# A change to a kernel

A Trainium2 kernel in raw Bass. Each change is traced through the code before it is run; then its result is given, and at the end why.

## The inputs

From the reference program:

~~~python
kernel_name = 'mk_prb_d1_jaxref_r8_7db5b9'
~~~

The reference program's inputs, by name, type and shape:

~~~text
L0_attn_hidden_states: float32 [16, 256, 256]
L0_attn_w_dkv: float32 [128, 256]
L0_attn_w_q: float32 [256, 256]
L0_attn_w_uk: float32 [256, 128]
L0_attn_w_uv: float32 [256, 128]
L0_attn_w_o: float32 [256, 256]
L0_ffn_gate_w: float32 [16, 256]
L0_ffn_expert_gate_up: float32 [16, 352, 256]
L0_ffn_expert_down: float32 [16, 256, 176]
L0_ffn_shared_gate_up: float32 [1408, 256]
L0_ffn_shared_down: float32 [256, 704]
L0_ffn_shared_gate_vec: float32 [1, 256]
~~~

## The kernel

This version passes the check below. Parts that the changes do not touch are left out, as marked.

~~~python
import itertools
from contextlib import ExitStack
import numpy as np
import concourse.bass as bass
from concourse import mybir
F32 = mybir.dt.float32
F16 = mybir.dt.float16
BF16 = mybir.dt.bfloat16
U32 = mybir.dt.uint32
I32 = mybir.dt.int32
ALU = mybir.AluOpType
ACT = mybir.ActivationFunctionType
AX_X = mybir.AxisListType.X
P = 128
B, S, H = 16, 256, 256
TOK = B * S
HEADS, HD, KV = 16, 16, 128
E, TOPK, I, SI = 16, 4, 176, 704
KC = H // P
GT = 512
NG = TOK // GT
TT = GT // P
BG = GT // S
NF = -(-SI // P)
TILES = TOK // P
SLOT_TILES = (TOK * TOPK + E * (P - 1)) // P
PRE = 1
U = 4
SLOT_TILES = -(-SLOT_TILES // U) * U
NR = E + 1
# ... lines 31 to 35 left out
HALF = P // 2
assert P < I <= P + HALF and SI == (NF - 1) * P + HALF
FW = 2 * KC * P + H
W_F = E * EW
W_Q = W_F + NF * FW
W_DKV = W_Q + KC * H
W_UKV = W_DKV + KC * KV
W_O = W_UKV + 2 * H
W_R = W_O + KC * H
RPAD = 32
# ... lines 46 to 50 left out
XS, WS = 16.0, 256.0
XW = XS * WS
# ... lines 53 to 57 left out
QT = S // P
STEPS = 6
# ... lines 60 to 62 left out
BANK_N, BANK_T, BANK_O, BANK_X = (0, 1), (2, 3), (4, 5), (6, 7)
# ... lines 64 to 68 left out
def key_unit(u):
    a, k = divmod(u, 6)
    if k < 2:
        return 1, 1 - k, [4 * a + j for j in range(4)]
    return 0, 1 - k % 2, [4 * a + 2 * ((k - 1) // 2 % 2) + j for j in range(2)]
def build(nc, x, wall, ident, mask, maskt, auxq, auxk, iota, tri, tids, jrow, out):
    x_v = x.rearrange("(g t p) h -> g p t h", p=P, t=TT)
    xb_v = x.rearrange("(n t p) h -> n p t h", p=P, t=QT)
# ... lines 77 to 79 left out
    base_d = nc.dram_tensor("base_d", (B, P, QT * H), F32, kind="Internal").ap()
# ... lines 81 to 83 left out
    with ExitStack() as ctx:
        def sb(name, shape, dt=F32):
            return ctx.enter_context(nc.sbuf_tensor(name, shape, dt))
        def sem(name):
            return ctx.enter_context(nc.semaphore(name))
        bank = [ctx.enter_context(nc.psum_tensor(f"bank{i}", [P, 512], F32)) for i in range(8)]
        bank16 = [b[:, :].bitcast(F16) for b in bank]
        whi = sb("whi", [P, W_ALL], F16)
        wlo = sb("wlo", [P, W_ALL], F16)
        xhi = sb("xhi", [P, KC, TOK], F16)
        xlo = sb("xlo", [P, KC, TOK], F16)
        idf = sb("idf", [P, P])
        idh = sb("idh", [P, P], F16)
# ... lines 97 to 111 left out
        def view(at, shape, dt=F32):
            n = int(np.prod(shape))
            n32 = n if dt in (F32, I32, U32) else n // 2
            v = arena[:, at:at + n32]
            if dt != F32:
                v = v.bitcast(dt)
            names = "abcd"[:len(shape)]
            if len(shape) > 1:
                v = v.rearrange(f"p ({' '.join(names)}) -> p {' '.join(names)}", **dict(zip(names[1:], shape[1:])))
            return v, at + n32
# ... lines 122 to 137 left out
        eq, a = view(a, [TILES, E, TOPK], F16)
        msk, a = view(a, [TILES, E], F16)
# ... lines 140 to 143 left out
        pre, a = view(a, [2, (TILES + 1) * E], F16)
# ... lines 145 to 156 left out
        xres, a = view(0, [QT, H])
        base, a = view(a, [QT, H])
        qT, a = view(a, [NBUF, 8, S], F16)
        kT, a = view(a, [NBUF, 8, S], F16)
        qhl, a = view(a, [2, 2 * S], F16)
        khl, a = view(a, [2, 2 * S], F16)
# ... lines 163 to 172 stand in the diff
        m16, a = view(a, [2, QT, 8], F16)
        mT, a = view(a, [2, QT * P], F16)
# ... lines 175 to 181 stand in the diff
        a = 11280
        xgh, a = view(a, [2, KC * P], F16)
        xgl, a = view(a, [2, KC * P], F16)
        sg, a = view(a, [2, I])
        hth, a = view(a, [2, 2 * P], F16)
        htl, a = view(a, [2, 2 * P], F16)
# ... lines 188 to 190 left out
        hhi, a = view(a, [3, GT], F16)
        hlo, a = view(a, [3, GT], F16)
# ... lines 193 to 218 left out
        te_step = sem("te_step")
        pos_ps = sem("pos_ps")
        place_done = sem("place_done")
# ... lines 222 to 227 left out
        xres_in = sem("xres_in")
        c_ps = sem("c_ps")
        chi_done = sem("chi_done")
        clo_done = sem("clo_done")
        k_ps = sem("k_ps")
        khi_done = sem("khi_done")
        klo_done = sem("klo_done")
        q_ps = sem("q_ps")
        qhi_done = sem("qhi_done")
        qlo_done = sem("qlo_done")
# ... lines 238 to 241 left out
        v_ps = sem("v_ps")
        v_done = sem("v_done")
# ... lines 244 to 246 left out
        mt_ps = sem("mt_ps")
        mt_done = sem("mt_done")
        m_in = [sem(f"m_in{i}") for i in range(2)]
        t_ps = sem("t_ps")
# ... lines 251 to 257 stand in the diff
        base_done = sem("base_done")
        bs_done = sem("bs_done")
        xg_in = [sem(f"xg_in{i}") for i in range(U)]
        tx_ps = sem("tx_ps")
# ... lines 262 to 284 left out
        block = ctx.enter_context(nc.Block())
        def cols(off, n, m):
            return whi[:, off + n * m:off + (n + 1) * m], wlo[:, off + n * m:off + (n + 1) * m]
        def link(eng, sem_, base_, ins, n):
# ... lines 289 to 295 stand in the diff
            def take(i, u, k):
                n = i * U + u - k
                r = i if u >= k else i - 1
                if steps[k] is None or (isinstance(i, int) and not 0 <= n < SLOT_TILES):
# ... lines 300 to 304 left out
            with eng.Fori(1, last) as i:
# ... lines 306 to 308 left out
            for u in range(3):
                for k in range(4):
                    take(last, u, k)
        @block.sync
        def _(sp):
# ... lines 314 to 318 left out
            for dst, src in ((idf[:, :], ident), (maskf[:, :], mask), (masktf[:, :], maskt), (iot[:, :], iota),
                             (trif[:, :], tri), (tid[:, :], tids), (jr[0:1, :], jrow)):
                sp.dma_start(dst, src).then_inc(const_in, 16)
            for n, (c, m) in enumerate(SMALL):
# ... lines 323 to 336 left out
            for n, (c, m) in enumerate(SHARED):
# ... lines 338 to 342 left out
            sp.wait_ge(place_done, 2)
            sp.dma_start(xres, xb_v[0]).then_inc(xres_in, 16)
# ... lines 345 to 348 left out
            def planes_out(m, w, hl, planes, done):
                for c, p in enumerate(planes):
# ... lines 351 to 353 left out
                    sp.dma_start(dst[64 * e:64 * e + 48, m % NBUF],
                                 qk_d[m % 2, w, :, :, :, e].rearrange("c d i t -> (c d) i t")).then_inc(landed, 16)
            def peaks_in(n, a):
                sp.wait_ge(mt_done, 2 * n + a + 1)
# ... lines 358 to 367 stand in the diff
                    planes_out(m, 1, khl, (0, 1, 0), k_out)
                    if m >= NBUF:
                        sp.wait_ge(t_ps, 12 * (m - NBUF) + 12)
# ... lines 371 to 373 left out
                    sp.wait_ge(qlo_done, m + 1)
                    planes_out(m, 0, qhl, (0, 0, 1), q_out)
                if 0 <= n < B:
                    peaks_in(n, 0)
# ... lines 378 to 388 stand in the diff
                sp.dma_start(yout[:, g % 3].rearrange("p (b t) h -> p b (t h)", b=BG), base_v[g]).then_inc(base_in[g % 3], 16)
            for g in range(3):
                base_load(g)
            with sp.Fori(0, SLOT_TILES // U) as i:
# ... lines 393 to 404 left out
        def _(pool):
            nc.gpsimd.memset(ids[:, :], 0).then_inc(zero_done, 1)
            def weights_lo(count, u, c, m):
                pool.wait_ge(whi_done, count)
                nc.gpsimd.tensor_tensor(wlo[:, c], stage[u][:, 0:m], whi[:, c], ALU.subtract).then_inc(wlo_done, 1)
# ... lines 410 to 416 left out
            for n, (c, m) in enumerate(SHARED):
                weights_lo(n + 3 + E, n % 2, slice(c, c + m), m)
            pool.wait_ge(wlo_done, 2 + E + len(SHARED))
            nc.gpsimd.tensor_copy(whi[HALF:, W_Q - H:W_Q], wlo[HALF:, W_Q - H:W_Q]).then_inc(pair_done, 1)
            pool.wait_ge(pair_done, E + 1)
            pool.wait_ge(place_done, 2)
# ... lines 423 to 436 left out
            with pool.Fori(2, TILES // 2 + 1) as i:
                scatter(i)
            width = E
# ... lines 440 to 447 stand in the diff
            for i in range(2):
                pool.wait_ge(scat[i], 64 * TILES // 2)
            nc.gpsimd.dma_start(ids[:, :], ids_d.rearrange("(p j) a -> p (j a)", p=P)).then_inc(ids_in, 16)
            pool.wait_ge(ids_in, 16)
            pool.wait_ge(xs_done, 16 * NG + 16)
            with pool.Fori(0, SLOT_TILES // U) as i:
# ... lines 454 to 460 left out
            for u in range(U):
                pool.wait_ge(ys_done[u], 16 * SLOT_TILES // U + 16)
# ... lines 463 to 472 left out
        def _(act):
            def weights_hi(count, u, c, m):
                act.wait_ge(w_in[u], count)
                nc.scalar.activation(whi[:, c], stage[u][:, 0:m], ACT.Copy, scale=WS)
                nc.scalar.activation(stage[u][:, 0:m], stage[u][:, 0:m], ACT.Copy, scale=WS).then_inc(whi_done, 1)
            for n, (c, m) in enumerate(SMALL):
                act.wait_ge(w_in[n], 16)
                nc.scalar.activation(whi[:, c:c + m], stage[n][:, 0:m], ACT.Copy, scale=WS).then_inc(whi_done, 1)
            with act.Fori(0, NG) as g:
                for c in range(KC):
                    act.wait_ge(xt_ps, g * KC + c + 1)
                    nc.scalar.activation(xhi[:, c, bass.ds(g * GT, GT)], bank[c][:, :], ACT.Copy, scale=XS)\
# ... lines 485 to 487 left out
            for n, (c, m) in enumerate(SHARED):
                if n == 1:
                    act.wait_ge(top_done, NG)
                    nc.scalar.activation(e4, d4, ACT.Exp, scale=1.0 / XW)
                    nc.scalar.activation(tz, zs[:, :, 0], ACT.Tanh, scale=0.5 / XW).then_inc(e4_done, 1)
                weights_hi(16 * (2 + NG + n // 2), n % 2, slice(c, c + m), m)
            def exps(tu):
                act.wait_ge(t_ps, tu + 1)
                if tu >= 4:
                    act.wait_ge(pv_ps, (tu - 4) // 2 + 1)
                nc.scalar.activation(prob[:, tu % 4], bank[BANK_T[tu % 2]][:, :], ACT.Exp, scale=1.0 / SC).then_inc(exp_done, 1)
            def peaks(n, a):
# ... lines 500 to 546 stand in the diff
            def silu(n, u):
                act.wait_ge(gu_ps, n + 1)
                nc.scalar.activation(sg[:, u % 2], bank[2 + u % 2][:, 0:I], ACT.Silu, scale=1.0 / XW).then_inc(sg_done, 1)
            def inner_hi(n, u):
                act.wait_ge(th_ps, n + 1)
                nc.scalar.activation(hth[:, u % 2], bank[4 + u % 2][:, 0:2 * P], ACT.Copy).then_inc(hth_done, 1)
            def rows_out(n, u, rounds):
# ... lines 554 to 557 left out
                nc.scalar.activation(yb[:, u], bank[6][:, 0:H], ACT.Copy, scale=1.0 / XW).then_inc(y_done[0], 1)
            steps = (rows_hi, silu, inner_hi, rows_out)
            expert_rounds(act, steps)
            def shared_silu(i):
                f = i % NF
                rows = slice(0, P if f < NF - 1 else HALF)
# ... lines 564 to 566 left out
                nc.scalar.activation(sgs[rows, i % 2], bank[2 * (i % 2)][rows, :], ACT.Silu, scale=1.0 / XW)\
                  .then_inc(silu_done, 1)
            def shared_hi(i):
                f = i % NF
                rows = slice(0, P if f < NF - 1 else HALF)
# ... lines 572 to 574 left out
                if f == NF - 1:
                    nc.scalar.activation(hhi[HALF:, i % 3], hf[rows, i % 2], ACT.Copy)
                nc.scalar.activation(hhi[rows, i % 3], hf[rows, i % 2], ACT.Copy).then_inc(fhi_done, 1)
# ... lines 578 to 583 left out
        def _(dve):
            V = nc.vector
            def norm(g):
                dve.wait_ge(x_in, g * 16 + 16)
                for t in range(TT):
                    last = V.bn_stats(stats[:, t], xin[:, t])
                last.then_inc(stat_done, 1)
                dve.wait_ge(stat_done, g + 1)
                V.memset(nwt, 0.0)
                for t in range(TT):
                    last = V.bn_aggr(mv[:, t], stats[:, t])
                last.then_inc(ln_stat, 1)
# ... lines 596 to 610 left out
                for t in range(TT):
                    V.tensor_scalar(xn[:, t], xin[:, t], mv[:, t, 0:1], rstd[:, t:t + 1],
                                    ALU.subtract, ALU.mult).then_inc(xn_done, 1)
            STEPS = 4
            def top(g):
# ... lines 616 to 625 left out
                for t in range(TT):
                    last = V.max(mx8[:, t], lg[:, t, 0:E])
# ... lines 628 to 631 left out
                for t in range(TT):
                    last = V.max_index(ix8[:, t], mx8[:, t], lg[:, t, 0:E])
                step(last)
                step(V.tensor_copy(ixf, ix8))
                for t in range(TT):
                    last = V.tensor_tensor(eq[:, bass.ds(g * TT + t, 1)].rearrange("p a e k -> p (a e) k"),
# ... lines 638 to 644 left out
            def rows_turned_lo(g):
                for c in range(KC):
                    dve.wait_ge(xhi_done, g * KC + c + 1)
                    V.scalar_tensor_tensor(xlo[:, c, bass.ds(g * GT, GT)], bank[c][:, :], XS, xhi[:, c, bass.ds(g * GT, GT)],
                                           ALU.mult, ALU.subtract).then_inc(xlo_done, 1)
# ... lines 650 to 679 left out
            with nc.allow_low_precision("counts up to 32"):
                step(V.tensor_copy(pre[:, 0, E:], mskf))
                for d in (1, 2, 4, 8, 16):
                    n = d * E
                    V.tensor_copy(pre[:, 1 - src, 0:n + E], pre[:, src, 0:n + E])
                    ins = V.tensor_tensor(pre[:, 1 - src, n + E:], pre[:, src, n + E:], pre[:, src, E:-n], ALU.add)
# ... lines 686 to 691 left out
            step(V.tensor_reduce(s4, e4, AX_X, ALU.add))
            step(V.reciprocal(r4, s4))
            V.tensor_tensor(cw4[:, :, :], e4, r4.rearrange("p (t a) -> p t a", a=1).broadcast_to([P, TILES, TOPK]), ALU.mult)
            V.tensor_scalar(sgate[:, :], tz, 1.0, 0.5 / XW, ALU.add, ALU.mult)
            dve.wait_ge(pos_ps, 1)
            step(V.tensor_scalar(nti, bank[1][:, 0:E], float(P - 1), None, ALU.add))
# ... lines 698 to 700 left out
            for d in (1, 2, 4, 8):
                step(V.tensor_tensor(b_[:, E:2 * E], a_[:, E:2 * E], a_[:, E - d:2 * E - d], ALU.add))
# ... lines 703 to 705 left out
            step(V.scalar_tensor_tensor(slf, first.rearrange("p (a e) -> p a e", a=1).broadcast_to([P, TILES, E]), float(P),
                                        bank[0][:, :].rearrange("p (t e) -> p t e", e=E), ALU.mult, ALU.add))
            step(V.tensor_tensor(prod.rearrange("p t (e k) -> p t e k", k=TOPK).rearrange("p t e k -> p (t e) k"),
                                 eq.rearrange("p t e k -> p (t e) k"),
                                 slf.rearrange("p t (e a) -> p (t e) a", a=1).broadcast_to([P, TILES * E, TOPK]), ALU.mult))
            step(V.tensor_reduce(slk.rearrange("p (t k) -> p t k", k=TOPK),
                                 prod.rearrange("p t (e k) -> p t k e", k=TOPK), AX_X, ALU.add))
# ... lines 713 to 715 left out
            step(V.tensor_scalar(ti, slot[:, :], P.bit_length() - 1, None, ALU.logical_shift_right))
            step(V.tensor_copy(slk, ti))
            V.scalar_tensor_tensor(place[:, :], pf, float(SLOT_TILES), slk, ALU.mult, ALU.add).then_inc(place_done, 1)
# ... lines 719 to 731 stand in the diff
                dve.wait_ge(s_ps, gu + 1)
                i = pairs[0] - 4 * a
                V.tensor_reduce(nm[:, a, qt, e, i:i + len(pairs)],
                                bank[BANK_N[gu % 2]][:, :].rearrange("p (h k) -> p h k", k=nk * P),
                                AX_X, ALU.max, negate=True).then_inc(max_done, 1)
            def peaks16(n, a):
# ... lines 738 to 752 stand in the diff
            for g, n, s in supersteps():
                m = n + 1
                for pos in range(2):
                    gu = 2 * g + pos
                    if 0 <= gu < 12 * B:
# ... lines 758 to 789 stand in the diff
                                       ALU.subtract).then_inc(xgl_done, 1)
            def inner(n, u):
                dve.wait_ge(sg_done, n + 1)
                V.scalar_tensor_tensor(hx[:, u % 2, 0:I], bank[2 + u % 2][:, I:2 * I], XS / XW, sg[:, u % 2],
                                       ALU.mult, ALU.mult)
                V.scalar_tensor_tensor(hx[:, u % 2, P + HALF:I + HALF], bank[2 + u % 2][:, I + P:2 * I], XS / XW,
                                       sg[:, u % 2, P:I], ALU.mult, ALU.mult).then_inc(h_done, 1)
            def inner_lo(n, u):
                dve.wait_ge(hth_done, n + 1)
                V.scalar_tensor_tensor(htl[:, u % 2], bank[4 + u % 2][:, 0:2 * P], 1.0, hth[:, u % 2], ALU.mult,
                                       ALU.subtract).then_inc(htl_done, 1)
            def rows_out(n, u, rounds):
# ... lines 802 to 805 left out
                V.tensor_scalar(yb[:, u], bank[7][:, 0:H], 1.0 / XW, None, ALU.mult).then_inc(y_done[1], 1)
            expert_rounds(dve, (rows_lo, inner, inner_lo, rows_out))
            def shared_mul(i):
                f = i % NF
                dve.wait_ge(silu_done, i + 1)
                if f < NF - 1:
                    dve.wait_ge(u_ps, i // NF * (NF - 1) + f + 1)
                    rows, up = slice(0, P), bank[2 * (i % 2) + 1][:, :]
                else:
                    rows, up = slice(0, HALF), bank[2 * (i % 2)][HALF:, :]
                if i >= 2:
                    dve.wait_ge(flo_done, i - 1)
                V.scalar_tensor_tensor(hf[rows, i % 2], up, XS / XW, sgs[rows, i % 2],
                                       ALU.mult, ALU.mult).then_inc(f_done, 1)
            def shared_lo(i):
                rows = slice(0, P if i % NF < NF - 1 else HALF)
# ... lines 822 to 824 left out
                V.tensor_tensor(hlo[rows, i % 3], hf[rows, i % 2], hhi[rows, i % 3], ALU.subtract).then_inc(flo_done, 1)
# ... lines 826 to 834 left out
            def tokens_out(g, t):
# ... lines 836 to 838 left out
                V.scalar_tensor_tensor(yout[:, g % 3, t], d, sgate[:, g * TT + t:g * TT + t + 1], yout[:, g % 3, t],
                                       ALU.mult, ALU.add).then_inc(tok_done, 1)
# ... lines 841 to 854 left out
        def _(pe):
            mm = nc.tensor.matmul
            def three(dst, pairs, start=True, stop=True, **more):
                n = 0
                for (lh, ll), (rh, rl) in pairs:
                    for a, b in ((lh, rh), (lh, rl), (ll, rh)):
                        last = mm(dst, a, b, start=start and n == 0, stop=stop and n == 3 * len(pairs) - 1, **more)
                        n += 1
                return last
            pe.wait_ge(prep, 1)
            pe.wait_ge(small_done, 2)
            with pe.Fori(0, NG) as g:
                pe.wait_ge(xn_done, g * TT + TT)
                for c in range(KC):
                    for t in range(TT):
                        last = nc.tensor.transpose(bank[c][:, t * P:(t + 1) * P], xn[:, t, c * P:(c + 1) * P], idf[:, :])
                    last.then_inc(xt_ps, 1)
                pe.wait_ge(xhi_done, g * KC + KC)
                pe.wait_ge(xlo_done, g * KC + KC)
                for t in range(TT):
                    ts = bass.ds(g * GT + t * P, P)
                    last = three(bank[2][:, t * RPAD:t * RPAD + NR],
                                 [((xhi[:, k, ts], xlo[:, k, ts]), [w[:, 0:NR] for w in cols(W_R, k, RPAD)]) for k in range(KC)])
                last.then_inc(rt_ps, 1)
# ... lines 879 to 881 left out
            mm(bank[1][:, 0:E], onesh[:, :], pre[:, PRE, TILES * E:], start=True, stop=True).then_inc(pos_ps, 1)
            pe.wait_ge(place_done, 2)
            pe.wait_ge(aux_in, 16 * 4 * NBUF)
            def row_scores(gu):
                n, u = divmod(gu, 12)
                qt, e, pairs = row_unit(u)
# ... lines 888 to 892 left out
                r, w = slice(64 * e, 64 * e + ROWS - 1), (qt + 1) * P
                for j, i in enumerate(pairs):
                    mm(bank[BANK_N[gu % 2]][:, j * w:(j + 1) * w], qT[r, n % NBUF, i, qt * P:(qt + 1) * P],
                       kT[r, n % NBUF, i, 0:w], start=j == 0, stop=False, skip_group_check=True)
                    yield
            def key_scores(tu):
                n, u = divmod(tu, 12)
                kt, e, pairs = key_unit(u)
                if u % 6 == 0:
                    pe.wait_ge(m_in[u // 6], 32 * n + 32)
                if tu >= 2:
                    pe.wait_ge(exp_done, tu - 1)
                r, w = slice(64 * e, 64 * e + ROWS), (2 - kt) * P
                for j, i in enumerate(pairs):
                    mm(bank[BANK_T[tu % 2]][:, j * w:(j + 1) * w], kT[r, n % NBUF, i, kt * P:(kt + 1) * P],
                       qT[r, n % NBUF, i, kt * P:S], start=j == 0, stop=False, skip_group_check=True)
                    yield
            def row_mask(gu):
                qt, e, pairs = row_unit(gu % 12)
                dst = bank[BANK_N[gu % 2]][:, :].rearrange("p (h k) -> p h k", k=(qt + 1) * P)
                mm(dst[:, :, qt * P:(qt + 1) * P], idb[:, :],
                   maskb[:, :].rearrange("p (a k) -> p a k", a=1).broadcast_to([P, len(pairs), P]),
                   start=False, stop=True, skip_group_check=True).then_inc(s_ps, 1)
            def key_mask(tu):
                kt, e, pairs = key_unit(tu % 12)
                dst = bank[BANK_T[tu % 2]][:, :].rearrange("p (h q) -> p h q", q=(2 - kt) * P)
                mm(dst[:, :, 0:P], idb[:, :],
                   masktb[:, :].rearrange("p (a k) -> p a k", a=1).broadcast_to([P, len(pairs), P]),
                   start=False, stop=True, skip_group_check=True).then_inc(t_ps, 1)
# ... lines 922 to 935 stand in the diff
                pe.wait_ge(exp_done, 2 * p + 2)
# ... lines 937 to 963 stand in the diff
                    ts = key_scores(tu) if 0 <= tu < 12 * B else iter(())
                    for _ in itertools.zip_longest(ns, ts):
                        pass
                for pos in range(2):
                    if 0 <= 2 * g + pos < 12 * B:
                        row_mask(2 * g + pos)
# ... lines 970 to 1017 stand in the diff
            pe.wait_ge(te_step, E.bit_length() + 1)
            offs = [pe.alloc_register(f"expert_columns{u}") for u in range(U)]
            def expert(n, u):
# ... lines 1021 to 1023 left out
            def rows(n, u, rounds):
                pe.wait_ge(xg_in[u], rounds * 16 + 16)
                pe.wait_ge(xgl_done, n + 1)
                for c in range(KC):
                    last = nc.tensor.transpose(bank[u % 2][:, c * P:(c + 1) * P], xg[:, u, c * P:(c + 1) * P], idf[:, :])
                last.then_inc(tx_ps, 1)
            def gate_up(n, u):
# ... lines 1031 to 1033 left out
                three(bank[2 + u % 2][:, 0:GU],
                      [((xgh[:, u % 2, c * P:(c + 1) * P], xgl[:, u % 2, c * P:(c + 1) * P]),
                        [w[:, bass.ds(off + c * GU, GU)] for w in (whi, wlo)]) for c in range(KC)]).then_inc(gu_ps, 1)
            def turn(n, u):
                pe.wait_ge(h_done, n + 3)
                pe.wait_ge(htl_done, n + 1)
                for c in range(2):
                    last = nc.tensor.transpose(bank[4 + u % 2][:, c * P:(c + 1) * P], hx[:, u % 2, c * P:(c + 1) * P], idf[:, :])
                last.then_inc(th_ps, 1)
            def down(n, u, rounds):
# ... lines 1044 to 1047 left out
                three(y, [((hth[:, u % 2, 0:P], htl[:, u % 2, 0:P]),
                           [w[:, bass.ds(off + KC * GU, H)] for w in (whi, wlo)])], stop=False)
                c = off + KC * GU + H
                mm(y, hth[:, u % 2, P:2 * P], whi[:, bass.ds(c, H)], start=False, stop=False)
                mm(y, htl[0:I - P, u % 2, P:2 * P], whi[0:I - P, bass.ds(c, H)], start=False, stop=True).then_inc(y_ps, 1)
# ... lines 1053 to 1072 left out
            def shared_up(i):
# ... lines 1074 to 1080 left out
                if f < NF - 1:
                    three(bank[2 * (i % 2) + 1][:, :],
                          [(cols(off, KC + k, P), (xhi[:, k, gs], xlo[:, k, gs])) for k in range(KC)]).then_inc(u_ps, 1)
            def shared_down(i):
# ... lines 1085 to 1089 left out
                for t in range(TT):
                    ts = slice(t * P, (t + 1) * P)
                    d = bank[4 + 2 * (g % 2) + t // 2][:, (t % 2) * H:(t % 2 + 1) * H]
                    hi, lo = hhi[:, i % 3, ts], hlo[:, i % 3, ts]
                    if f < NF - 1:
                        last = three(d, [((hi, lo), (whi[:, o:o + H], wlo[:, o:o + H]))],
                                     start=f == 0 and t % 2 == 0, stop=False, skip_group_check=True)
                    else:
                        mm(d, hi, whi[:, o:o + H], start=False, stop=False, skip_group_check=True)
                        last = mm(d, lo[0:HALF], whi[0:HALF, o:o + H], start=False, stop=True, skip_group_check=True)
                last.then_inc(d_ps, 1)
            pe.wait_ge(y_done[0], SLOT_TILES // 2 + 1)
            pe.wait_ge(y_done[1], SLOT_TILES // 2 + 1)
# ... lines 1103 to 1107 left out
def weight_columns(w_dkv, w_q, w_uk, w_uv, w_o, gate_w, gate_up, down, shared_gate_up, shared_down, shared_vec):
    f32 = np.float32
    out = np.zeros((P, W_ALL), f32)
    for e in range(E):
        dst = out[:, e * EW:(e + 1) * EW]
        dst[:, :KC * GU] = gate_up[e].T.reshape(KC, P, GU).transpose(1, 0, 2).reshape(P, KC * GU)
        dst[:, KC * GU:KC * GU + H] = down[e].T[:P]
        dst[:I - P, KC * GU + H:] = down[e].T[P:]
        dst[HALF:HALF + I - P, KC * GU + H:] = down[e].T[P:]
    full = (NF - 1) * P
    gate = np.concatenate([shared_gate_up[:SI], shared_gate_up[SI + full:]])
    up = np.concatenate([shared_gate_up[SI:SI + full], np.zeros((P, H), f32)])
    dn = np.concatenate([shared_down.T, shared_down.T[full:]])
    gu = np.stack([gate.reshape(NF, P, KC, P), up.reshape(NF, P, KC, P)], 1).transpose(4, 0, 1, 3, 2).reshape(P, NF, 2 * KC * P)
    out[:, W_F:W_Q] = np.concatenate([gu, dn.reshape(NF, P, H).transpose(1, 0, 2)], 2).reshape(P, W_Q - W_F)
    def chunked(w, n):
        return w.T.reshape(-1, P, n).transpose(1, 0, 2).reshape(P, -1)
    def by_parity(w):
        return w.reshape(HEADS // 2, 2, HD, -1).transpose(1, 0, 2, 3).reshape(H, -1)
# ... lines 1127 to 1133 stand in the diff
    return out
def constants():
    f32 = np.float32
    p = np.arange(P)
    ident = np.eye(P, dtype=f32)
    mask = np.where(p[None, :] > p[:, None], NEG, 0).astype(f32)
    auxq, auxk = np.zeros((2, 16, 8, S), np.float16)
    pos = np.arange(S)
# ... lines 1142 to 1146 left out
    jrow = np.arange(SLOT_TILES, dtype=f32)[None, :]
    return ident, mask, mask.T.copy(), auxq, auxk, iota, tri, tids, jrow
def kernel(**inputs):
# ... lines 1150 to 1157 left out
    arrays = {"x": np.ascontiguousarray(a["L0_attn_hidden_states"].reshape(TOK, H)), "wall": wall, "ident": ident,
# ... lines 1159 to 1167 left out
~~~

## The check

Each version is built for the chip and then run in the instruction-level simulator with its race detector on. The run must end, and the outputs must be finite and agree with the reference within bounds. A version can fail by a data race, a semaphore race, a deadlock, NaN or inf, wrong values, a read of memory that it has not written, or a refusal by the build. The simulator fills memory that was never written with NaN and refuses most reads of bytes that still belong to an earlier tile. The race detector takes semaphore waits and drains, with what follows from them, as order. Queue order serves between TensorE's matmuls and transposes, except in the row-tile case below; on another engine it does not order a compute instruction's write after an earlier compute instruction's read, whatever the distance. It also counts as data races, when nothing orders them, two engines on one PSUM bank and 32-partition quadrant, reads included; two matmuls from different row tiles of one tiling mode into one bank and quadrant; and two Pool instructions in which different Q7 cores both read or both write the same 16 partitions, the cores being counted from each operand's start partition. A wait on an engine's compute instruction covers its earlier compute instructions. Most reads of SBUF or PSUM bytes last written under another tensor's name are refused, padding included.

## Change 1, to the kernel above

~~~diff
--- before.py
+++ after.py
@@ -163,10 +163,10 @@
         chi, a = view(a, [2, S], F16)
         clo, a = view(a, [2, S], F16)
         vst, a = view(a, [2 * QT, HEADS * 32])
-        ones32, a = view(a, [2, 32])
         prob, a = view(a, [4, 4 * P])
-        rec, a = view(a, [S])
-        oT, a = view(a, [KC, S])
+        osb, a = view(a, [2, 2 * S])
+        rec, a = view(a, [HEADS, 1])
+        oq, a = view(a, [QT, H])
         ohi, a = view(a, [KC, S], F16)
         olo, a = view(a, [KC, S], F16)
         nm, a = view(a, [2, QT, 2, 4])
@@ -175,7 +175,7 @@
         hx, a = view(a, [2, 2 * P])
         firsts, b = view(a, [E])
         jr, b = view(b, [SLOT_TILES])
-        ge, b = view(b, [SLOT_TILES, E])
+        ge, b = view(b, [SLOT_TILES, E], F16)
         xg, a = view(a, [U, H])
         idc, a = view(a, [U], I32)
         assert max(a, b) <= 17628
@@ -251,7 +251,10 @@
         exp_done = sem("exp_done")
         pv_ps = sem("pv_ps")
         rec_done = sem("rec_done")
-        o_used = sem("o_used")
+        osb_done = sem("osb_done")
+        ot_ps = sem("ot_ps")
+        oq_done = sem("oq_done")
+        oc_ps = sem("oc_ps")
         ohi_done = sem("ohi_done")
         olo_done = sem("olo_done")
         wo_ps = sem("wo_ps")
@@ -289,7 +292,7 @@
             ins.then_inc(sem_, 1)
             eng.wait_ge(sem_, base_ + n)
         def supersteps():
-            for g in range(-STEPS, STEPS * (B + 1) + 5):
+            for g in range(-STEPS - 3, STEPS * (B + 2) + 1):
                 yield g, g // STEPS, g % STEPS
         def expert_rounds(eng, steps):
             last = SLOT_TILES // U
@@ -358,10 +361,15 @@
                 for e in range(2):
                     sp.dma_start(qT[64 * e + 50:64 * e + 51, n % NBUF, 4 * a:4 * a + 4],
                                  mT[4 * e:4 * e + 4, a]).then_inc(m_in[a], 16)
-            for n in range(-1, B + 2):
+            for n in range(-1, B + 3):
                 m = n + 1
                 if 1 <= n <= B:
                     peaks_in(n - 1, 1)
+                if n >= 3:
+                    sp.wait_ge(base_done, n - 2)
+                    sp.dma_start(base_d[n - 3].rearrange("p (t h) -> p t h", t=QT), base).then_inc(bs_done, 16)
+                    if n - 2 < B:
+                        sp.dma_start(xres, xb_v[n - 2]).then_inc(xres_in, 16)
                 if m < B:
                     sp.wait_ge(khi_done, m + 1)
                     sp.wait_ge(klo_done, m + 1)
@@ -378,11 +386,6 @@
                 if m < B:
                     sp.wait_ge(q_out, 48 * m + 48)
                     planes_in(m, 0, qT, q_in)
-                if n >= 2:
-                    sp.wait_ge(base_done, n - 1)
-                    sp.dma_start(base_d[n - 2].rearrange("p (t h) -> p t h", t=QT), base).then_inc(bs_done, 16)
-                    if n - 1 < B:
-                        sp.dma_start(xres, xb_v[n - 1]).then_inc(xres_in, 16)
             sp.wait_ge(bs_done, 16 * B)
             base_v = base_d.rearrange("(g b) p h -> g p b h", b=BG)
             def base_load(g):
@@ -440,8 +443,9 @@
             while width > 1:
                 width //= 2
                 pool.wait_ge(te_step, E.bit_length() - width.bit_length())
-                nc.gpsimd.tensor_tensor(ge[0:1, :, 0:width], ge[0:1, :, 0:width], ge[0:1, :, width:2 * width],
-                                        ALU.add).then_inc(te_step, 1)
+                with nc.allow_low_precision("counts up to 16"):
+                    nc.gpsimd.tensor_tensor(ge[0:1, :, 0:width], ge[0:1, :, 0:width], ge[0:1, :, width:2 * width],
+                                            ALU.add).then_inc(te_step, 1)
             pool.wait_ge(te_step, E.bit_length())
             nc.gpsimd.tensor_scalar(texp[:, :], ge[0:1, :, 0], float(EW), float(-EW), ALU.mult, ALU.add).then_inc(te_step, 1)
             pool.wait_ge(te_step, E.bit_length() + 1)
@@ -500,47 +504,56 @@
                 act.wait_ge(mt_ps, 2 * n + a + 1)
                 if n >= 1:
                     act.wait_ge(m_in[a], 32 * n)
-                nc.scalar.copy(mT[0:8, a], bank16[BANK_X[1]][0:8, 0:QT * P]).then_inc(mt_done, 1)
+                nc.scalar.copy(mT[0:8, a], bank16[BANK_X[0]][0:8, 0:QT * P]).then_inc(mt_done, 1)
+            def outputs_kept(n, a):
+                act.wait_ge(pv_ps, 6 * n + 3 * a + 3)
+                if n >= 1:
+                    act.wait_ge(ot_ps, 2 * n)
+                nc.scalar.activation(osb[:, a], bank[BANK_O[a]][:, :], ACT.Copy).then_inc(osb_done, 1)
             for g, n, s in supersteps():
                 m = n + 1
                 if s == 0 and 1 <= n <= B:
                     peaks(n - 1, 1)
-                if s == 3 and 0 <= n < B:
-                    peaks(n, 0)
+                if s == 0 and 2 <= n <= B + 1:
+                    outputs_kept(n - 2, 1)
+                if s == 3 and 1 <= n <= B:
+                    outputs_kept(n - 1, 0)
                 for pos in range(2):
                     tu = 2 * (g - LAG_T) + pos
                     if 0 <= tu < 12 * B:
                         exps(tu)
-                if s == 0 and m < B:
-                    act.wait_ge(c_ps, m + 1)
-                    if m >= 2:
-                        act.wait_ge(v_ps, m - 1)
-                    nc.scalar.activation(chi[:, m % 2], bank[BANK_X[0]][:, 0:S], ACT.Copy, scale=XS / XW).then_inc(chi_done, 1)
-                if s == 1 and m < B:
+                if s == 0 and 0 <= m < B:
                     act.wait_ge(k_ps, m + 1)
                     if m >= 1:
                         act.wait_ge(k_out, 48 * m)
                     nc.scalar.activation(khl[:, 0], bank[BANK_X[1]][:, :], ACT.Copy, scale=QS / XW).then_inc(khi_done, 1)
-                if s == 1 and n >= 2:
-                    act.wait_ge(o_used, 2 * (n - 2) + 2)
-                    if n >= 3:
-                        act.wait_ge(wo_ps, n - 2)
-                    nc.scalar.activation(ohi, oT, ACT.Copy).then_inc(ohi_done, 1)
-                if s == 2 and m < B:
+                if s == 1 and 0 <= m < B:
                     act.wait_ge(q_ps, m + 1)
                     if m >= 1:
                         act.wait_ge(q_out, 48 * m)
                     nc.scalar.activation(qhl[:, 0], bank[BANK_X[0]][:, :], ACT.Copy, scale=QS / XW).then_inc(qhi_done, 1)
-                if s == 3 and 0 <= n < B:
+                if s == 2 and 0 <= n < B:
                     act.wait_ge(v_ps, n + 1)
                     if n >= 2:
                         act.wait_ge(pv_ps, 6 * (n - 2) + 6)
                     for t in range(QT):
                         last = nc.scalar.activation(
-                            vst[:, (n % 2) * QT + t].rearrange("p (i f d) -> p i f d", f=4, d=HD)[:, :, 0:4:3],
-                            bank[BANK_X[0]][:, t * H:(t + 1) * H].rearrange("p (i e d) -> p i e d", e=2, d=HD),
+                            vst[:, (n % 2) * QT + t].rearrange("p (h f) -> p h f", f=32)[:, :, 0:HD],
+                            bank[BANK_X[0]][:, t * H:(t + 1) * H].rearrange("p (h d) -> p h d", d=HD),
                             ACT.Copy, scale=XS / XW)
                     last.then_inc(v_done, 1)
+                if s == 3 and 0 <= n < B:
+                    peaks(n, 0)
+                if s == 3 and n + 2 < B:
+                    act.wait_ge(c_ps, n + 3)
+                    if n >= 0:
+                        act.wait_ge(v_ps, n + 1)
+                    nc.scalar.activation(chi[:, n % 2], bank[BANK_X[1]][:, 0:S], ACT.Copy, scale=XS / XW).then_inc(chi_done, 1)
+                if s == 4 and 2 <= n <= B + 1:
+                    act.wait_ge(oc_ps, n - 1)
+                    if n >= 3:
+                        act.wait_ge(wo_ps, n - 2)
+                    nc.scalar.activation(ohi.rearrange("p k t -> p (k t)"), bank[BANK_X[0]][:, :], ACT.Copy).then_inc(ohi_done, 1)
             def rows_hi(n, u):
                 act.wait_ge(tx_ps, n + 1 + U)
                 nc.scalar.activation(xgh[:, u % 2], bank[u % 2][:, 0:2 * P], ACT.Copy, scale=XS).then_inc(xgh_done, 1)
@@ -719,13 +732,7 @@
             dve.wait_ge(place_done, 1)
             dve.wait_ge(xs_done, 16 * NG + 16)
             dve.wait_ge(wlo_done, 2 + E + len(SHARED))
-            vpad = vst.rearrange("p b (i e d) -> p (b i) e d", e=2, d=32)
-            V.memset(vpad[:, :, 0, HD:2 * HD], 0.0)
-            V.memset(vpad[:, :, 1, 0:HD], 0.0)
-            V.memset(ones32[:, 0, 0:HD], 1.0)
-            V.memset(ones32[:, 0, HD:2 * HD], 0.0)
-            V.memset(ones32[:, 1, 0:HD], 0.0)
-            V.memset(ones32[:, 1, HD:2 * HD], 1.0).then_inc(place_done, 1)
+            V.memset(vst.rearrange("p b (h f) -> p (b h) f", f=32)[:, :, HD:], 1.0).then_inc(place_done, 1)
             def row_max(gu):
                 qt, e, pairs = row_unit(gu % 12)
                 a, nk = gu % 12 // 6, qt + 1
@@ -738,15 +745,17 @@
                 dve.wait_ge(max_done, 12 * n + 6 * a + 6)
                 V.tensor_scalar(m16[:, a], nm[:, a].rearrange("p q e j -> p q (e j)"), 1.0 / 16, None,
                                 ALU.mult).then_inc(m16_done, 1)
-            def half_out(n, a):
-                dve.wait_ge(pv_ps, 6 * n + 3 * a + 3)
-                if 2 * n + a:
-                    dve.wait_ge(o_used, 2 * n + a)
-                V.reciprocal(rec, bank[BANK_O[a]][:, S:2 * S]).then_inc(rec_done, 1)
-                dve.wait_ge(rec_done, 2 * n + a + 1)
+            def rows_out_of(n, t):
+                dve.wait_ge(ot_ps, 2 * n + t + 1)
+                if 2 * n + t:
+                    dve.wait_ge(oq_done, 2 * n + t)
+                turned = bank[BANK_X[1]][:, :].rearrange("p (h f) -> p h f", f=32)
+                V.reciprocal(rec, turned[:, :, HD:HD + 1]).then_inc(rec_done, 1)
+                dve.wait_ge(rec_done, 2 * n + t + 1)
                 if n >= 1:
-                    dve.wait_ge(olo_done, n)
-                V.tensor_tensor(oT[:, a], bank[BANK_O[a]][:, 0:S], rec, ALU.mult).then_inc(o_used, 1)
+                    dve.wait_ge(oc_ps, n)
+                V.tensor_tensor(oq[:, t].rearrange("p (h d) -> p h d", d=HD), turned[:, :, 0:HD],
+                                rec.broadcast_to([P, HEADS, HD]), ALU.mult).then_inc(oq_done, 1)
             V.tensor_tensor(ge[0:1], jr[0:1, :].rearrange("p (j a) -> p j a", a=1).broadcast_to([1, SLOT_TILES, E]),
                             firsts[0:1].rearrange("p (a e) -> p a e", a=1).broadcast_to([1, SLOT_TILES, E]),
                             ALU.is_ge).then_inc(te_step, 1)
@@ -758,32 +767,31 @@
                         row_max(gu)
                 if s in (2, 5) and 0 <= n < B:
                     peaks16(n, s // 3)
-                if s == 0 and n >= 2:
-                    half_out(n - 2, 1)
-                if s == 3 and 1 <= n <= B:
-                    half_out(n - 1, 0)
-                if s == 0 and m < B:
-                    dve.wait_ge(chi_done, m + 1)
-                    V.scalar_tensor_tensor(clo[:, m % 2], bank[BANK_X[0]][:, 0:S], XS / XW, chi[:, m % 2], ALU.mult,
-                                           ALU.subtract).then_inc(clo_done, 1)
-                if s == 1 and m < B:
+                if s == 0 and 3 <= n <= B + 2:
+                    dve.wait_ge(xres_in, 16 * (n - 2))
+                    if n >= 4:
+                        dve.wait_ge(bs_done, 16 * (n - 3))
+                    dve.wait_ge(wo_ps, n - 2)
+                    V.scalar_tensor_tensor(base.rearrange("p t h -> p (t h)"), bank[BANK_X[1]][:, :], 1.0 / XW,
+                                           xres.rearrange("p t h -> p (t h)"), ALU.mult, ALU.add).then_inc(base_done, 1)
+                if s == 0 and 0 <= m < B:
                     dve.wait_ge(khi_done, m + 1)
                     V.scalar_tensor_tensor(khl[:, 1], bank[BANK_X[1]][:, :], QS / XW, khl[:, 0], ALU.mult,
                                            ALU.subtract).then_inc(klo_done, 1)
-                if s == 2 and n >= 2:
-                    dve.wait_ge(ohi_done, n - 1)
-                    V.tensor_tensor(olo, oT, ohi, ALU.subtract).then_inc(olo_done, 1)
-                if s == 2 and m < B:
+                if s == 1 and 0 <= m < B:
                     dve.wait_ge(qhi_done, m + 1)
                     V.scalar_tensor_tensor(qhl[:, 1], bank[BANK_X[0]][:, :], QS / XW, qhl[:, 0], ALU.mult,
                                            ALU.subtract).then_inc(qlo_done, 1)
-                if s == 4 and n >= 2:
-                    dve.wait_ge(xres_in, 16 * (n - 1))
-                    if n >= 3:
-                        dve.wait_ge(bs_done, 16 * (n - 2))
-                    dve.wait_ge(wo_ps, n - 1)
-                    V.scalar_tensor_tensor(base.rearrange("p t h -> p (t h)"), bank[BANK_X[1]][:, :], 1.0 / XW,
-                                           xres.rearrange("p t h -> p (t h)"), ALU.mult, ALU.add).then_inc(base_done, 1)
+                if s in (2, 3) and 2 <= n <= B + 1:
+                    rows_out_of(n - 2, s - 2)
+                if s == 3 and n + 2 < B:
+                    dve.wait_ge(chi_done, n + 3)
+                    V.scalar_tensor_tensor(clo[:, n % 2], bank[BANK_X[1]][:, 0:S], XS / XW, chi[:, n % 2],
+                                           ALU.mult, ALU.subtract).then_inc(clo_done, 1)
+                if s == 5 and 2 <= n <= B + 1:
+                    dve.wait_ge(ohi_done, n - 1)
+                    V.tensor_tensor(olo.rearrange("p k t -> p (k t)"), bank[BANK_X[0]][:, :],
+                                    ohi.rearrange("p k t -> p (k t)"), ALU.subtract).then_inc(olo_done, 1)
             def rows_lo(n, u):
                 dve.wait_ge(xgh_done, n + 1)
                 V.scalar_tensor_tensor(xgl[:, u % 2], bank[u % 2][:, 0:2 * P], XS, xgh[:, u % 2], ALU.mult,
@@ -922,14 +930,13 @@
             def peaks_turned(n, a):
                 pe.wait_ge(m16_done, 2 * n + a + 1)
                 if a == 0:
-                    if n + 1 < B:
-                        pe.wait_ge(klo_done, n + 2)
-                    else:
-                        pe.wait_ge(mt_done, 2 * n)
+                    pe.wait_ge(v_done, n + 1)
                 elif n >= 2:
-                    pe.wait_ge(base_done, n - 1)
+                    pe.wait_ge(olo_done, n - 1)
+                else:
+                    pe.wait_ge(mt_done, 2 * n + 1)
                 for qt in range(QT):
-                    last = nc.tensor.transpose(bank16[BANK_X[1]][0:8, qt * P:(qt + 1) * P], m16[:, a, qt], idh[:, :])
+                    last = nc.tensor.transpose(bank16[BANK_X[0]][0:8, qt * P:(qt + 1) * P], m16[:, a, qt], idh[:, :])
                 last.then_inc(mt_ps, 1)
             def values(p):
                 n, a, pr = p // 6, p % 6 // 3, p % 3
@@ -937,27 +944,91 @@
                 if pr == 0:
                     pe.wait_ge(v_done, n + 1)
                     if n >= 1:
-                        pe.wait_ge(o_used, 2 * (n - 1) + a + 1)
+                        pe.wait_ge(osb_done, 2 * (n - 1) + a + 1)
                 o = bank[BANK_O[a]]
-                for part in range(2):
-                    for tu in (2 * p, 2 * p + 1):
-                        kt, e, pairs = key_unit(tu % 12)
-                        w = (2 - kt) * P
-                        for j, i in enumerate(pairs):
-                            c = 32 * (i % 4)
-                            h = 2 * i + e
-                            left = ones32[:, e] if part else vst[:, (n % 2) * QT + kt, 32 * h:32 * h + 32]
-                            last = mm(o[c:c + 32, part * S + kt * P:part * S + S], left, prob[:, tu % 4, j * w:(j + 1) * w],
-                                      start=pr == 0 and part == 0 and tu % 2 == 0, stop=pr == 2,
-                                      skip_group_check=True)
+                for tu in (2 * p, 2 * p + 1):
+                    kt, e, pairs = key_unit(tu % 12)
+                    w = (2 - kt) * P
+                    for j, i in enumerate(pairs):
+                        c = 32 * (i % 4)
+                        h = 2 * i + e
+                        last = mm(o[c:c + 32, e * S + kt * P:(e + 1) * S], vst[:, (n % 2) * QT + kt, 32 * h:32 * h + 32],
+                                  prob[:, tu % 4, j * w:(j + 1) * w], start=pr == 0 and tu % 2 == 0, stop=pr == 2,
+                                  skip_group_check=True)
                 last.then_inc(pv_ps, 1)
+            def keys(m):
+                pe.wait_ge(clo_done, m + 1)
+                if m >= 4:
+                    pe.wait_ge(base_done, m - 3)
+                for e in range(2):
+                    last = three(bank[BANK_X[1]][:, e * S:(e + 1) * S],
+                                 [(cols(W_UKV, e, P), (chi[:, m % 2], clo[:, m % 2]))])
+                last.then_inc(k_ps, 1)
+            def queries(m):
+                if m >= 2:
+                    pe.wait_ge(mt_done, 2 * (m - 1))
+                elif m == 1:
+                    pe.wait_ge(qlo_done, 1)
+                ts = slice(m * S, (m + 1) * S)
+                for e in range(2):
+                    last = three(bank[BANK_X[0]][:, e * S:(e + 1) * S],
+                                 [([w[:, e * P:(e + 1) * P] for w in cols(W_Q, k, H)], (xhi[:, k, ts], xlo[:, k, ts]))
+                                  for k in range(KC)])
+                last.then_inc(q_ps, 1)
+            def value_rows(n):
+                if n + 1 < B:
+                    pe.wait_ge(qlo_done, n + 2)
+                else:
+                    pe.wait_ge(mt_done, 2 * n)
+                for t in range(QT):
+                    ts = slice(t * P, (t + 1) * P)
+                    last = three(bank[BANK_X[0]][:, t * H:(t + 1) * H],
+                                 [((chi[:, n % 2, ts], clo[:, n % 2, ts]), cols(W_UKV, 1, H))])
+                last.then_inc(v_ps, 1)
+            def compressed(m):
+                if m >= 4:
+                    pe.wait_ge(oq_done, 2 * (m - 4) + 2)
+                elif m >= 1:
+                    pe.wait_ge(klo_done, m)
+                ts = slice(m * S, (m + 1) * S)
+                three(bank[BANK_X[1]][:, 0:S],
+                      [(cols(W_DKV, k, KV), (xhi[:, k, ts], xlo[:, k, ts])) for k in range(KC)]).then_inc(c_ps, 1)
+            def outputs_turned(n, t):
+                pe.wait_ge(osb_done, 2 * n + 2)
+                if t:
+                    pe.wait_ge(oq_done, 2 * n + 1)
+                elif n + 3 < B:
+                    pe.wait_ge(klo_done, n + 4)
+                elif n >= 1:
+                    pe.wait_ge(base_done, n)
+                for b in range(4):
+                    last = nc.tensor.transpose(bank[BANK_X[1]][:, b * P:(b + 1) * P],
+                                               osb[:, b // 2, (b % 2) * S + t * P:(b % 2) * S + (t + 1) * P], idf[:, :])
+                last.then_inc(ot_ps, 1)
+            def outputs_back(n):
+                pe.wait_ge(oq_done, 2 * n + 2)
+                if n + 2 < B:
+                    pe.wait_ge(mt_done, 2 * (n + 2) + 1)
+                elif n + 2 == B:
+                    pe.wait_ge(mt_done, 2 * B)
+                else:
+                    pe.wait_ge(olo_done, n)
+                for k in range(KC):
+                    for t in range(QT):
+                        last = nc.tensor.transpose(bank[BANK_X[0]][:, k * S + t * P:k * S + (t + 1) * P],
+                                                   oq[:, t, k * P:(k + 1) * P], idf[:, :])
+                last.then_inc(oc_ps, 1)
+            def projected(n):
+                pe.wait_ge(olo_done, n + 1)
+                pe.wait_ge(clo_done, min(n + 5, B))
+                for t in range(QT):
+                    ts = slice(t * P, (t + 1) * P)
+                    last = three(bank[BANK_X[1]][:, t * H:(t + 1) * H],
+                                 [((ohi[:, k, ts], olo[:, k, ts]), cols(W_O, k, H)) for k in range(KC)])
+                last.then_inc(wo_ps, 1)
             for g, n, s in supersteps():
-                m = n + 1
                 if s == 0 and 1 <= n <= B:
                     peaks_turned(n - 1, 1)
-                if s == 3 and 0 <= n < B:
-                    peaks_turned(n, 0)
-                both = []
                 for pos in range(2):
                     gu, tu = 2 * g + pos, 2 * (g - LAG_T) + pos
                     ns = row_scores(gu) if 0 <= gu < 12 * B else iter(())
@@ -970,48 +1041,24 @@
                 for pos in range(2):
                     if 0 <= 2 * (g - LAG_T) + pos < 12 * B:
                         key_mask(2 * (g - LAG_T) + pos)
-                if s == 0 and m < B:
-                    if m >= 2:
-                        pe.wait_ge(v_done, m - 1)
-                    ts = slice(m * S, (m + 1) * S)
-                    three(bank[BANK_X[0]][:, 0:S],
-                          [(cols(W_DKV, k, KV), (xhi[:, k, ts], xlo[:, k, ts])) for k in range(KC)]).then_inc(c_ps, 1)
-                if s == 1 and m < B:
-                    pe.wait_ge(clo_done, m + 1)
-                    if n >= 1:
-                        pe.wait_ge(mt_done, 2 * (n - 1) + 2)
-                    for e in range(2):
-                        last = three(bank[BANK_X[1]][:, e * S:(e + 1) * S],
-                                     [(cols(W_UKV, e, P), (chi[:, m % 2], clo[:, m % 2]))])
-                    last.then_inc(k_ps, 1)
-                if s == 2 and m < B:
-                    pe.wait_ge(clo_done, m + 1)
-                    ts = slice(m * S, (m + 1) * S)
-                    for e in range(2):
-                        last = three(bank[BANK_X[0]][:, e * S:(e + 1) * S],
-                                     [([w[:, e * P:(e + 1) * P] for w in cols(W_Q, k, H)], (xhi[:, k, ts], xlo[:, k, ts]))
-                                      for k in range(KC)])
-                    last.then_inc(q_ps, 1)
+                if s == 1 and 0 <= n + 1 < B:
+                    queries(n + 1)
+                if s == 2 and 0 <= n < B:
+                    value_rows(n)
                 if s == 3 and 0 <= n < B:
-                    if m < B:
-                        pe.wait_ge(qlo_done, m + 1)
-                    for t in range(QT):
-                        ts = slice(t * P, (t + 1) * P)
-                        last = three(bank[BANK_X[0]][:, t * H:(t + 1) * H],
-                                     [((chi[:, n % 2, ts], clo[:, n % 2, ts]), cols(W_UKV, 1, H))])
-                    last.then_inc(v_ps, 1)
-                if s == 4 and n >= 2:
-                    pe.wait_ge(olo_done, n - 1)
-                    pe.wait_ge(mt_done, min(2 * n + 1, 2 * B))
-                    if n > B:
-                        pe.wait_ge(base_done, n - 2)
-                    for t in range(QT):
-                        ts = slice(t * P, (t + 1) * P)
-                        last = three(bank[BANK_X[1]][:, t * H:(t + 1) * H],
-                                     [((ohi[:, k, ts], olo[:, k, ts]), cols(W_O, k, H)) for k in range(KC)])
-                    last.then_inc(wo_ps, 1)
+                    peaks_turned(n, 0)
+                if s == 4 and 2 <= n <= B + 1:
+                    outputs_back(n - 2)
                 if 0 <= g - LAG_V < STEPS * B:
                     values(g - LAG_V)
+                if s == 0 and 0 <= n + 1 < B:
+                    keys(n + 1)
+                if s in (1, 2) and 2 <= n <= B + 1:
+                    outputs_turned(n - 2, s - 1)
+                if s == 3 and n + 2 < B:
+                    compressed(n + 2)
+                if s == 5 and 2 <= n <= B + 1:
+                    projected(n - 2)
             pe.wait_ge(wlo_done, 2 + E + len(SHARED))
             pe.wait_ge(base_done, B)
             pe.wait_ge(pair_done, E + 1)
@@ -1127,7 +1174,7 @@
     out[:, W_Q:W_DKV] = chunked(by_parity(w_q), H)
     out[:, W_DKV:W_UKV] = chunked(w_dkv, KV)
     out[:, W_UKV:W_O] = np.concatenate([by_parity(w_uk).T, w_uv.T], 1)
-    out[:, W_O:W_R] = chunked(w_o, H)
+    out[:, W_O:W_R] = chunked(w_o.reshape(H, 2, TT, 2, HD).transpose(0, 1, 3, 2, 4).reshape(H, H), H)
     r = np.zeros((RPAD, H), f32)
     r[:E], r[E:NR] = gate_w, shared_vec
     out[:, W_R:] = chunked(r, RPAD)
~~~

### Trace

1. Hunks in order.
- Arena: `ones32` and `oT` go; `osb` [2, 512], `rec` [16, 1], `oq` [2, 256] arrive; `ge` becomes F16.
- Semaphores: `o_used` is replaced by `osb_done`, `ot_ps`, `oq_done`, `oc_ps`.
- `supersteps` now runs g = -9..108.
- SP: the `base` store and `xres` load move earlier, one iteration later in n.
- Pool: the `ge` adds sit under `allow_low_precision`.
- ACT: `peaks` reads bank 6; new `outputs_kept`; chi, khi, qhi, v and ohi get new steps, chi and ohi new banks too.
- DVE: `vst` padding becomes 1.0; `half_out` becomes `rows_out_of`; base, clo, klo, qlo and olo are rescheduled.
- PE: `values` no longer multiplies ones; seven helper functions use banks 6 and 7.
- Host: the inputs of `w_o` are permuted.

2. Space. The attention part grows by -64 + 1024 - 240 + 0 = 720 words. SLOT_TILES = 144, so `ge` falls from 2304 to 1152 words. The old `b` end was at most 17628, so the new one is at most 17628 + 720 - 1152 = 17196. The `a` branch adds 1028 after `hx` where the old `b` branch added 2464, so its new end is at most 17628 - 1436 + 720 = 16912. The assert holds. `firsts`, `jr` and `ge` move up 720 words; the pre-attention views that could meet them are left out, so nothing more can be concluded there.

3. `ge` in F16: is the arithmetic legal and exact? DVE writes 0 or 1, Pool adds to at most 16, and both are exact. Every add is inside the permission and waits on `te_step`. `xg` overlies `ge`, but the gather follows Pool's wait for E.bit_length()+1, which follows the last `ge` read. Closed.

4. Softmax sums. `vst` columns 16..31 of each head hold 1.0, written before `place_done` reaches 2, which PE awaits. ACT writes only `[:, :, 0:HD]`. One matmul therefore gives 16 value rows and 16 sum rows in a 32-partition quadrant.

5. Accumulation in `values`. `key_unit` gives k=0: kt=1, e=1, four pairs; k=1: kt=1, e=0, four pairs; k=2: kt=0, e=1, pairs 0,1; k=3: e=0, pairs 2,3; k=4: e=1, pairs 2,3; k=5: e=0, pairs 0,1. At pr=0 the even unit starts all four quadrants and writes columns 384:512. Does the missing start at e=0 lose anything? The Trainium skill's PSUM page says a start clears the whole bank in the written quadrants, and a write without it overwrites where the bit is clear. Columns 128:256 are overwritten at k=1. kt=0 then overwrites the first 128 columns of its half and adds to the second. Both halves are fully covered. Pairs 0,1 with e=1 and pairs 2,3 with e=0 get no stop, but last_mm has no effect on the hardware, and `row_scores` columns outside the mask are likewise read without one. Closed.

6. Layout. `osb[a]` has row 32j+f and column e*256+token. Block b = 2a+e transposed gives column b*128+32j+f, so slot h' = 8a+4e+j, with its sum at f=16. `rec` is [P,16,1], broadcast to [P,16,16]. The true head is 2(4a+j)+e = 8a+2j+e. The host reshape (H, 2, 4, 2, 16) is (out, a, j, e, d), and the transpose makes it (out, a, e, j, d). This matches `oq`. `outputs_back` writes k*256+t*128, equal to the flattened [KC, S] of `ohi`. Values keep scale XS, so the final 1/XW is right. Each DVE op has at most one PSUM tensor input.

7. Bank 6 in period n: peaks(n-1,1) at s0, queries(n+1) at s1, values(n) at s2, peaks(n,0) at s3, outputs_back(n-2) at s4. Is each previous reader awaited?
- queries m=5 waits `mt_done` 8, which is peaks (3,1); m=1 waits `qlo_done` 1.
- value_rows(5) waits `qlo_done` 7; value_rows(15) waits `mt_done` 30, which is (14,1), the last user.
- peaks_turned(n,0) waits `v_done` n+1.
- outputs_back(3) waits `mt_done` 11, which is (5,0); index 14 waits 32, which is (15,1); index 15 waits `olo_done` 15.
- peaks_turned(n,1) waits `olo_done` n-1, index n-2; for n<2 it waits (n,0).
Each qlo and olo follows its ACT reader, so ACT and DVE do not share the bank. Closed.

8. Bank 7 in period n: base read of n-3, keys(n+1), turned(n-2,0), turned(n-2,1), compressed(n+2), projected(n-2) at s5.
- keys(4), in period 3, waits `base_done` 1; keys(1..3) follow their own compressed, covered by `clo_done` m+1.
- turned(0,0) waits `klo_done` 4, keys(3); turned(13,0) waits `base_done` 13, projected(12).
- turned(n,1) waits `oq_done` 2n+1.
- compressed(4) waits `oq_done` 2, index (0,1); compressed(1) waits `klo_done` 1.
- projected(0) waits `clo_done` 5; projected(12) waits 16, and `olo_done` 13 implies both `rows_out_of` reads.
Closed.

9. SBUF reuse.
- `chi[:, n%2]` for batch n+2 waits `v_ps` n+1, after every reader of batch n; clo follows `chi_done`.
- `osb` (n,a) waits `ot_ps` 2n; `values` waits `osb_done` before refilling the bank.
- `rec` is rewritten only after `oq_done` 2n+t, and is read after `rec_done`.
- `oq` for n waits `oc_ps` n.
- `ohi` waits `wo_ps` n-2; olo inherits that through `ohi_done`.
- `vst` waits `pv_ps` 6(n-2)+6.

10. `base` and `xres`. For n=3, DVE waits `xres_in` 16 and `wo_ps` 1. SP then waits `base_done` 1, stores index 0 and loads x[1]. At n=4 DVE waits 32 and `bs_done` 16. At n=18 SP stores index 15 and loads nothing; g=108 is n=18, s=0, so DVE issues it. `bs_done` reaches 16*B. Counts agree.

11. First trips: g=-9 does compressed(0) and chi/clo; g=-6 keys(0), g=-5 queries(0), g=-3 compressed(1), with `chi[:, 1]` fresh. Negative modulo is sound.

12. Deadlock. At s0 ACT does `peaks`, then `outputs_kept(n-2,1)`, before this step's exps. It needs values p=6n-7, issued on PE at 6n-7+LAG_V; the old DVE `half_out` had that step too. At a lag of 7 or less PE can still issue it, since `key_scores` needs only exps of earlier steps and `values` needs an older pair. At s3 PE now issues `peaks_turned(n,0)` after the scores. Would `key_scores` want `m_in[0]` of batch n in that step? Only if LAG_T were 3 or less; LAG_T and LAG_V are on left-out lines. With LAG_T of 4 or more it closes. SP awaits `base_done` after `peaks_in(n-1,1)`; DVE's base at s0 needs projected of the previous s5 and `row_max` of rows loaded in the previous SP iteration. At s2 turned(…,1) needs DVE's `rows_out_of(…,0)`, fed by PE's s1. At s3 compressed needs `rows_out_of(…,1)`, fed by s2. No cycle appears.

13. Hand-over. PE awaits `base_done` B, which follows projected(15) and, through it, every `osb`, `oq` and `prob` reader, so expert writes from 11280 on are ordered. `hx` only moved up.

14. Weighing. No certain fault was found. Remaining risk is the unseen lags (a hang) and arena neighbours of the moved `firsts`/`jr`. The riskiest new access is the rotation of bank 7, with `compressed` overwriting the turned outputs; `pe.wait_ge(oq_done, 2 * (m - 4) + 2)` closes it. The forecast is a pass.

Verdict before the run: it passes the check (chance of passing: 84 in 100).

### Result

The version passed the check. It also gave the right result on a Trainium2 chip.

## Why change 1 passed

A near version deadlocked:

~~~text
DeadlockException: Deadlock detected!
simulate(): machine quiescent with 21 timeline(s) still parked — deadlock:
  core 0 I-10306: parked on SemWait { wait: SyncWait { sync_type: semaphore, id: 175, ant_name: Some("tx_ps"), wait_mode: sem_ge_reg, wait_value: None, wait_reg: Some("Pool_tmp_831") }, receive_overhead_ns: 8 }
  core 0 I-1446: parked on SemWait { wait: SyncWait { sync_type: semaphore, id: 154, ant_name: Some("mt_ps"), wait_mode: sem_ge_imm, wait_value: Some(4), wait_reg: None }, receive_overhead_ns: 4 }
[cut]
~~~

From that version to this one:

~~~diff
--- before.py
+++ after.py
@@ -932,8 +932,8 @@
                 if a == 0:
                     pe.wait_ge(v_done, n + 1)
-                elif n >= 1:
-                    pe.wait_ge(olo_done, n)
+                elif n >= 2:
+                    pe.wait_ge(olo_done, n - 1)
                 else:
-                    pe.wait_ge(mt_done, 1)
+                    pe.wait_ge(mt_done, 2 * n + 1)
                 for qt in range(QT):
                     last = nc.tensor.transpose(bank16[BANK_X[0]][0:8, qt * P:(qt + 1) * P], m16[:, a, qt], idh[:, :])
~~~

The easiest place to break was `peaks_turned(n, 1)`, issued on PE at s=0 of period n+1. Bank 6 was last used by `outputs_back(n-2)` at s=4 of period n, and `olo` at s=5 read it and raised `olo_done` to n-1. So `pe.wait_ge(olo_done, n - 1)` is the smallest count that protects the bank, and its producers are already queued on PE. For n=1 no turned output exists yet; the last user is `peaks(1, 0)`, which `mt_done` 3 covers.

The near version waited `olo_done` n. For n=1 that is 1, raised only at s=5 of period 2 after `outputs_back(0)` at s=4, and PE would issue that after the wait at s=0 of period 2. PE therefore blocks itself. `mt_done` then stays at 3. The message shows a timeline parked on `mt_ps` at 4, which fits ACT's `act.wait_ge(mt_ps, 2 * n + a + 1)` for (1, 1). PE's own wait is in the cut part, so that pair is likely, not named. The `tx_ps` waiter is likely downstream, since its transposes come later on PE.

The deciding rule comes from the code: an in-order queue must not wait for a count that only its own later instructions make possible.

The trace in hindsight. Step 7 decided the bank order, with the exact index: "peaks_turned(n,1) waits `olo_done` n-1, index n-2". It tested that the wait is late enough, not that it can be met at s=0. Step 12 says "No cycle appears" without tracing this wait, and step 14 ranks bank 7 as riskiest, while the near version broke on bank 6. Step 12 rested on the unprinted LAG_T and LAG_V, and step 2 on unprinted arena neighbours; the simulator pass settles both doubts for the check, and the chip run gave the right result.

To carry over. When a shared PSUM bank's rotation is rescheduled, test each new wait twice: that its count covers the last reader, and that every instruction needed to reach the count precedes the wait on the waiting engine's own queue.
